# A change to a kernel

A Trainium2 kernel in raw Bass. Each change is traced through the code before it is run; then its result is given, and at the end why.

## The inputs

The reference program's inputs, by name, type and shape:

~~~text
x: float32 [32, 64, 256]
ctx_1024: float32 [32, 64, 128]
fside_BxSx2_0: float32 [32, 64, 2]
L0_xattn_Wq: float32 [256, 256]
L0_xattn_Wkv: float32 [128, 512]
L0_xattn_Wout: float32 [256, 256]
L0_xattn_bout: float32 [256]
L0_ffn_gamma: float32 [256]
L0_ffn_beta: float32 [256]
L0_ffn_mu: float32 [256, 16, 128]
L0_ffn_scale: float32 [1]
L0_ffn_W1: float32 [16, 256, 64]
L0_ffn_b1: float32 [16, 64]
L0_ffn_W2: float32 [16, 64, 256]
L0_ffn_b2: float32 [16, 256]
~~~

## The kernel

This version passes the check below. Parts that the changes do not touch are left out, as marked.

~~~python
import concourse.bass as bass
from concourse import mybir
from contextlib import ExitStack
F32 = mybir.dt.float32
F32R = mybir.dt.float32r
ALU = mybir.AluOpType
ACT = mybir.ActivationFunctionType
AX = mybir.AxisListType
P = 128
BATCH, SEQ, DIM, CDIM = 32, 64, 256, 128
TILES = BATCH * SEQ // P
KD = DIM // P
HEADS, HD = 32, 8
EXPERTS, SLOTS, HID = 16, 128, 64
ES = EXPERTS * SLOTS
BANK = 512
LN_EPS = 1e-5
L2_EPS = 1e-12
ROPE_FREQ = (1.0, 0.01)
SAFE = 80.0
GROUPS = 4
HC = HID + 1
def wait(eng, sem, value):
    if isinstance(value, int) and value <= 0:
        return
    eng.wait_ge(sem, value)
def build(nc, x, ctx_in, pos, Wq, Wkv, Wout, bout, gamma, beta, mu, scale, W1, b1, W2, b2, out):
    ctx = ExitStack()
    with ctx:
        def sb(name, *shape, dt=F32):
            return ctx.enter_context(nc.sbuf_tensor(name, list(shape), dt))
        def split(name, *shape):
            return sb(name + "_h", *shape, dt=F32R), sb(name + "_l", *shape, dt=F32R)
        def sem(name):
            return ctx.enter_context(nc.semaphore(name))
        ident = sb("ident", P, P)
        ones = sb("ones", P, P)
# ... lines 38 to 41 left out
        w12_raw = sb("w12_raw", P, 2, ES)
        w1 = split("w1", P, KD, EXPERTS * HID)
        w2 = split("w2", P, EXPERTS // 2, DIM)
        mu_ss = sb("mu_ss", P, EXPERTS)
        mu_r = sb("mu_r", P, 5, EXPERTS)
        b2s = sb("b2s", EXPERTS, DIM)
        boutb = sb("boutb", P, DIM)
# ... lines 49 to 58 left out
        xa = sb("xa", P, TILES, DIM)
        ctile = sb("ctile", P, 2, CDIM)
        st1 = sb("st1", P, TILES, 6)
        ln1 = sb("ln1", P, 8, TILES)
# ... lines 63 to 71 left out
        vb = sb("vb", P, 2, 2, 2, 272)
# ... lines 73 to 82 left out
        xlT = split("xlT", P, KD, P)
        eb = sb("eb", P, EXPERTS, SLOTS)
        es = sb("es", P, EXPERTS)
        rs = sb("rs", P, 2)
        rh = sb("rh", P, EXPERTS, 2)
        gT = split("gT", P, EXPERTS // 2, P)
        esT = sb("esT", EXPERTS, P)
        bank = [ctx.enter_context(nc.psum_tensor(f"bank{i}", [P, BANK], F32)) for i in range(8)]
        x_loaded = [sem("x_loaded0"), sem("x_loaded1")]
# ... lines 92 to 105 left out
        rope_ready = sem("rope_ready")
        musq_ready = sem("musq_ready")
        muss_ready = sem("muss_ready")
        mask_done = sem("mask_done")
        muss_step = sem("muss_step")
        muss_clamped = sem("muss_clamped")
        mur_step = sem("mur_step")
        mur_ready = sem("mur_ready")
# ... lines 114 to 124 left out
        st1_ready = sem("st1_ready")
        var1_step = sem("var1_step")
        var1_ready = sem("var1_ready")
        r1_step = sem("r1_step")
        r1_ready = sem("r1_ready")
# ... lines 130 to 136 left out
        v_filled = sem("v_filled")
        ropeab_done = sem("ropeab_done")
        qk_roped = sem("qk_roped")
        v_ready = sem("v_ready")
# ... lines 141 to 148 left out
        o_filled = sem("o_filled")
# ... lines 150 to 173 left out
        xw_ready = sem("xw_ready")
        eT_filled = sem("eT_filled")
        eT_act = sem("eT_act")
        eT_dve = sem("eT_dve")
# ... lines 178 to 187 left out
        rs_step = sem("rs_step")
# ... lines 189 to 191 left out
        x_d = x.rearrange("b s d -> (b s) d").rearrange("(t p) d -> p t d", p=P)
# ... lines 193 to 195 left out
        def row(v, n):
            return v.rearrange("(a d) -> a d", a=1).broadcast_to([P, n])
        PER = BANK // (2 * HC)
        HG = [range(i, min(i + PER, EXPERTS)) for i in range(0, EXPERTS, PER)]
        GG = [(HG[i][0], HG[min(i + 1, len(HG) - 1)][-1] + 1) for i in range(0, len(HG), 2)]
        HB = (4, 5, 3)
        def flat(t):
            return t[:].rearrange("p a b -> p (a b)")
        wqkv_raw = flat(pT)[:, 0:(KD + 2) * DIM].rearrange("p (k n) -> p k n", n=DIM)
        w1_raw, w2_raw = w12_raw[:, 0, :], w12_raw[:, 1, :]
        musq = [flat(eb), w12_raw[:, 0, :]]
        masked = flat(eb)
        diag = w12_raw[:, 1, :].rearrange("p (e s) -> p e s", s=P)
        mu_rb = flat(eb)
        eT = mu_raw[:, 0, :].rearrange("p (e s) -> p e s", s=P)
# ... lines 211 to 214 left out
        XW = EXPERTS * 2 * HC
        xw = w12f[:, 0:XW].rearrange("p (e c) -> p e c", c=2 * HC)
        yo = w12f[:, XW:XW + 2 * DIM].rearrange("p (a d) -> p a d", d=DIM)
# ... lines 218 to 222 left out
        def _(sp):
            def load_ctx(t, p):
                wait(sp, xT_filled, t - 1)
                sp.dma_start(ctile[:, p, :], ctx_d[:, t, :]).then_inc(ctx_loaded[p], 16)
            def store(t, p):
                sp.wait_ge(yo_ready, t + 1)
                sp.dma_start(out_d[:, t, :], yo[:, p, :]).then_inc(stored[p], 16)
            sp.dma_start(xa[:, 0:2, :], x_d[:, 0:2, :]).then_inc(x_loaded[0], 16)
            load_ctx(0, 0)
            sp.dma_start(wqkv_raw[:, 0:KD, :], Wq.rearrange("(k p) n -> p k n", p=P)).then_inc(wqkv_loaded, 16)
            sp.dma_start(wqkv_raw[:, KD:KD + 2, :], Wkv.rearrange("p (k n) -> p k n", k=2)).then_inc(wqkv_loaded, 16)
            sp.dma_start(posb[:], pos_d).then_inc(pos_loaded, 16)
            sp.dma_start(boutb[:], row(bout, DIM)).then_inc(small_loaded, 16)
            sp.dma_start(scaleb[:], row(scale, 1)).then_inc(small_loaded, 16)
            load_ctx(1, 1)
            sp.dma_start(xa[:, 2:TILES, :], x_d[:, 2:TILES, :]).then_inc(x_loaded[1], 16)
            sp.dma_start(wo[:], Wout.rearrange("(k p) n -> p k n", p=P)).then_inc(wo_loaded, 16)
            sp.dma_start(mu_raw[:], mu.rearrange("(k p) e s -> p k (e s)", p=P)).then_inc(mu_loaded, 16)
            with sp.Fori(1, 4) as i:
                for p in range(2):
                    load_ctx(i * 2 + p, p)
            sp.wait_ge(rb_filled, 4)
            for k in range(KD):
                sp.dma_start(w1_raw[:, k * 1024:(k + 1) * 1024].rearrange("p (e h) -> p e h", h=HID),
# ... lines 247 to 264 left out
        def _(pool):
# ... lines 266 to 274 left out
            def rsqrt(a, r, tmp, step, base):
                n = r.shape[1]
                g.tensor_tensor(tmp[0], a, mhalf[:, 0:n], ALU.pow).then_inc(step, 1)
                g.tensor_tensor(tmp[2], a, mhalf[:, 0:n], ALU.mult).then_inc(step, 1)
                pool.wait_ge(step, base + 1)
                g.tensor_tensor(tmp[1], tmp[0], tmp[0], ALU.mult).then_inc(step, 1)
                pool.wait_ge(step, base + 3)
                g.tensor_tensor(tmp[1], tmp[1], tmp[2], ALU.mult).then_inc(step, 1)
                pool.wait_ge(step, base + 4)
                g.tensor_tensor(tmp[1], tmp[1], threehalf[:, 0:n], ALU.add).then_inc(step, 1)
                pool.wait_ge(step, base + 5)
                return g.tensor_tensor(r, tmp[0], tmp[1], ALU.mult)
            def norm_x(t, p):
                g.tensor_tensor(xc[:, p, :], xa[:, t, :], ln1[:, 4, t].unsqueeze(1).broadcast_to([P, DIM]),
                                ALU.subtract).then_inc(xc_done, 1)
                pool.wait_ge(xc_done, t + 1)
                wait(pool, xT_filled, t - 1)
                g.tensor_tensor(xn[:, p, :], xc[:, p, :], ln1[:, 6, t].unsqueeze(1).broadcast_to([P, DIM]),
                                ALU.mult).then_inc(xn_ready, 1)
                g.tensor_tensor(xa[:, t, :], xa[:, t, :], boutb[:], ALU.add).then_inc(xb_ready, 1)
            def deviations(L, t0, t1, step, base, done):
                rsqrt(L[:, 5, t0:t1], L[:, 6, t0:t1], (L[:, 1, t0:t1], L[:, 3, t0:t1], L[:, 7, t0:t1]), step, base)\
                    .then_inc(done, 1)
            def split_pool(raw, halves, base, done):
                high, low = halves
                g.tensor_copy(high, raw).then_inc(split_step, 1)
                pool.wait_ge(split_step, base + 1)
                g.tensor_tensor(low, raw, high.bitcast(F32), ALU.subtract).then_inc(done, 1)
            pool.wait_ge(var1_ready, 1)
            deviations(ln1, 0, 2, r1_step, 0, r1_ready)
            pool.wait_ge(small_loaded, 32)
            pool.wait_ge(r1_ready, 1)
            for t in range(2):
                norm_x(t, t)
            pool.wait_ge(var1_ready, 2)
            deviations(ln1, 2, TILES, r1_step, 5, r1_ready)
            pool.wait_ge(r1_ready, 2)
            for t in range(2, 4):
                norm_x(t, t - 2)
            pool.wait_ge(muss_clamped, 1)
            R = [mu_r[:, i, :] for i in range(5)]
            rsqrt(R[0], R[1], (R[2], R[3], R[4]), mur_step, 0).then_inc(mur_ready, 1)
            pool.wait_ge(mur_ready, 1)
            g.tensor_tensor(diag, ident[:].unsqueeze(1).broadcast_to([P, EXPERTS, P]),
                            R[1].unsqueeze(2).broadcast_to([P, EXPERTS, P]), ALU.mult).then_inc(diag_ready, 1)
            with pool.Fori(2, 4) as i:
                for p in range(2):
# ... lines 322 to 347 left out
            def affine(t, p):
                pool.wait_ge(z_ready, t + 1)
                g.tensor_tensor(xl[:, p, :], xl[:, p, :], gammab, ALU.mult).then_inc(aff_step, 1)
                pool.wait_ge(aff_step, t + 1)
                g.tensor_tensor(xl[:, p, :], xl[:, p, :], betab, ALU.add).then_inc(xl_ready, 1)
            def row_scale(t, p):
                s = sm2[:, p, :]
                pool.wait_ge(ss_clamped, t + 1)
                rsqrt(s[:, 0:1], s[:, 3:4], (s[:, 1:2], s[:, 2:3], s[:, 4:5]), rn_step, t * 6).then_inc(rn_step, 1)
                pool.wait_ge(rn_step, t * 6 + 6)
                wait(pool, e_ready, (t - 1) * 4)
                g.tensor_tensor(rn[:, p:p + 1], s[:, 3:4], scaleb[:], ALU.mult).then_inc(rn_ready, 1)
# ... lines 360 to 375 left out
        def _(act):
# ... lines 377 to 379 left out
            act.wait_ge(wqkv_loaded, 32)
            a.copy(flat(wqkv[0]), flat(wqkv_raw)).then_inc(wqkv_step, 1)
            def exp_group(t, p, gr):
                act.wait_ge(sub_done, t * 4 + gr + 1)
                a.activation(pb[:, p, gr], pb[:, p, gr], ACT.Exp, scale=HD ** -0.5).then_inc(p_ready, 1)
            def pT_copy(t, gr):
                act.wait_ge(pT_filled, t * 4 + gr + 1)
                a.copy(pT[:, 4 * gr:4 * gr + 4, :].rearrange("p a b -> p (a b)"), bank[6 + gr % 2][:])\
                    .then_inc(pT_ready, 1)
            def v_copy(t, p):
                act.wait_ge(v_filled, t + 1)
                for b in range(2):
                    for j in range(2):
                        src = bank[5][64 * b:64 * b + 64, 0:DIM].rearrange(
                            "p (m r j d) -> p r m j d", m=8, r=2, j=2)[:, :, :, j, :]
                        dst = vb[64 * j:64 * j + 64, p, b, :, 0:256].rearrange(
                            "p r (m c) -> p r m c", c=32)[:, :, :, 8 * j:8 * j + 8]
                        a.copy(dst, src).then_inc(v_ready, 1)
            def kq_copy(t):
                for half in range(2):
                    act.wait_ge(kq_filled, t * 3 + half + 1)
                    a.copy(kT[:, half], bank[half][:].rearrange("p (j n) -> p j n", j=4)).then_inc(kq_ready, 1)
                act.wait_ge(kq_filled, t * 3 + 3)
                a.copy(qT[:], bank[2][:, 0:DIM].rearrange("p (j n) -> p j n", j=2)).then_inc(kq_ready, 1)
            def step(s, p, before=True, after=True):
                for gr in range(GROUPS):
                    if before:
                        pT_copy(s - 1, gr)
                    exp_group(s, p, gr)
                if after:
                    v_copy(s + 1, 1 - p)
                    kq_copy(s + 1)
            act.wait_ge(consts_dve, 5)
            v_copy(0, 0)
            kq_copy(0)
            step(0, 0, before=False)
            act.wait_ge(mu_loaded, 16)
            for k in range(KD):
                a.activation(musq[k], mu_raw[:, k, :], ACT.Square).then_inc(musq_ready, 1)
            step(1, 1)
            with act.Fori(1, 3) as i:
# ... lines 421 to 432 left out
            def sumsq(t, p):
                act.wait_ge(xl_ready, t + 1)
                a.activation(sq, xl[:, p, :], ACT.Square, accum_out=ss[:, p:p + 1]).then_inc(ss_ready, 1)
            def slot_exps(t, p):
                act.wait_ge(rn_ready, t + 1)
                wait(act, es_ready, t)
                for c in range(4):
                    act.wait_ge(l_filled, t * 4 + c + 1)
                    a.activation(eb[:, 4 * c:4 * c + 4, :].rearrange("p a b -> p (a b)"), bank[c % 2][:], ACT.Exp,
                                 scale=rn[:, p:p + 1], bias=nshift[:]).then_inc(e_ready, 1)
            def eT_copy(t):
                for gr in (0, 2):
                    act.wait_ge(eT_filled, t * 4 + gr + 1)
                    a.copy(eT[:, 4 * gr:4 * gr + 4, :].rearrange("p a b -> p (a b)"),
                           bank[(6, 7, 0, 1)[gr]][:]).then_inc(eT_act, 1)
            def gelus(t):
                for i, (e0, e1) in enumerate(GG):
                    act.wait_ge(hn_ready, t * len(HG) + min(2 * i + 2, len(HG)))
                    a.activation(hb[:, e0:e1], hb[:, e0:e1], ACT.Gelu).then_inc(h_ready, 1)
            def gT_high(t):
                for c in range(2):
                    act.wait_ge(g_filled, t * 2 + c + 1)
                    a.copy(gT[0][:, 4 * c:4 * c + 4, :].rearrange("p a b -> p (a b)"), bank[(3, 6)[c]][:])\
                        .then_inc(gT_split, 1)
            def ffn_step(s, p, last=False, sums=True):
                eT_copy(s)
                gelus(s)
                if not last:
                    slot_exps(s + 1, 1 - p)
                gT_high(s)
                if sums:
                    sumsq(s + 2, p)
# ... lines 465 to 475 left out
        def _(dve):
# ... lines 477 to 486 left out
            def moments(st, L, t0, t1, var_scale, var_bias, step, base, done):
                L = [L[:, i, t0:t1] for i in range(8)]
                st = [st[:, t0:t1, i] for i in range(6)]
                v.tensor_tensor(L[0], st[1], st[4], ALU.add).then_inc(step, 1)
                v.tensor_tensor(L[1], st[1], st[4], ALU.subtract).then_inc(step, 1)
                v.tensor_tensor(L[2], st[2], st[5], ALU.add).then_inc(step, 1)
                dve.wait_ge(step, base + 3)
                v.tensor_scalar(L[4], L[0], 0.5, None, ALU.mult).then_inc(step, 1)
                v.tensor_tensor(L[3], L[1], L[1], ALU.mult).then_inc(step, 1)
                dve.wait_ge(step, base + 5)
                v.tensor_scalar(L[3], L[3], DIM / 4.0, None, ALU.mult).then_inc(step, 1)
                dve.wait_ge(step, base + 6)
                v.tensor_tensor(L[2], L[2], L[3], ALU.add).then_inc(step, 1)
                dve.wait_ge(step, base + 7)
                v.tensor_scalar(L[5], L[2], var_scale / DIM, var_bias, ALU.mult, ALU.add).then_inc(done, 1)
            dve.wait_ge(x_loaded[0], 16)
            for t in range(2):
                v.bn_stats(st1[:, t, :], xa[:, t, :]).then_inc(st1_ready, 1)
            dve.wait_ge(st1_ready, 2)
            moments(st1, ln1, 0, 2, 1.0, LN_EPS, var1_step, 0, var1_ready)
            PI = 3.141592653589793
            PI32 = 3.1415925
            TURN_HI, ROUND = 6.28125, 12582912.0
            TURN_LO = 2 * PI - TURN_HI
            dve.wait_ge(pos_loaded, 16)
            for f in range(2):
                v.tensor_scalar(ang[:, 1, :, :, f], posb[:], ROPE_FREQ[f], None, ALU.mult).then_inc(ang_step, 1)
            dve.wait_ge(ang_step, 2)
            v.tensor_scalar(ang[:, 0], ang[:, 1], PI / 2, None, ALU.add).then_inc(ang_step, 1)
            dve.wait_ge(ang_step, 3)
            v.tensor_scalar(turns[:], ang[:], 1 / (2 * PI), ROUND, ALU.mult, ALU.add).then_inc(ang_step, 1)
# ... lines 518 to 526 left out
            dve.wait_ge(ang_step, 7)
            v.tensor_scalar(af, af, PI32, -PI32, ALU.min, ALU.max).then_inc(ang_ready, 1)
            def xT_copy(t):
                dve.wait_ge(xT_filled, t + 1)
                v.tensor_copy(flat(xT[0]), bank[5][:, 0:3 * P]).then_inc(xT_split, 1)
                dve.wait_ge(xT_split, t + 1)
                v.tensor_tensor(flat(xT[1]), bank[5][:, 0:3 * P], flat(xT[0]).bitcast(F32), ALU.subtract)\
                    .then_inc(xT_ready, 1)
            def rope(t):
                dve.wait_ge(qk_filled, t + 1)
                src = bank[4][:].rearrange("p (h c) -> p h c", c=8)
                v.tensor_tensor(ra[:], src, cosb[:, t, :].unsqueeze(1).broadcast_to([P, 64, 8]), ALU.mult)\
                    .then_inc(ropeab_done, 1)
                v.tensor_tensor(rb[:], src, sinb[:, t, :].unsqueeze(1).broadcast_to([P, 64, 8]), ALU.mult)\
                    .then_inc(ropeab_done, 1)
                dve.wait_ge(ropeab_done, t * 2 + 2)
                for e in range(2):
                    v.tensor_tensor(qr[:].rearrange("p (n e) -> p n e", e=2)[:, :, e],
                                    ra[:, 0:32].rearrange("p h (c e) -> p (h c) e", e=2)[:, :, e],
                                    rb[:, 0:32].rearrange("p h (c e) -> p (h c) e", e=2)[:, :, 1 - e],
                                    ALU.add).then_inc(qk_roped, 1)
                    for half in range(2):
                        dst = kz[:, half].rearrange("p (j r) -> p j r", j=4)[:, :, 0:128].rearrange(
                            "p j (g q) -> p j g q", q=32)[:, :, :, 0:8].rearrange(
                            "p j g (c e) -> p j g c e", e=2)[:, :, :, :, e]
                        ka, kb = (z[:, 32 + 16 * half:48 + 16 * half].rearrange(
                            "p (g j) (c e) -> p j g c e", j=4, e=2) for z in (ra, rb))
                        v.tensor_tensor(dst, ka[:, :, :, :, e], kb[:, :, :, :, 1 - e], ALU.add)\
                            .then_inc(qk_roped, 1)
            def softmax_max(t, gr):
                dve.wait_ge(s_filled, t * 4 + gr + 1)
                v.reduce_max(mx[:, gr, :], bank[gr][:].rearrange("p (h k) -> p h k", k=SEQ), AX.X)\
                    .then_inc(max_done, 1)
            def softmax_sub(t, p, gr):
                dve.wait_ge(max_done, t * 4 + gr + 1)
                v.tensor_tensor(pb[:, p, gr], bank[gr][:].rearrange("p (h k) -> p h k", k=SEQ),
                                mx[:, gr, :].unsqueeze(2).broadcast_to([P, 8, SEQ]), ALU.subtract)\
                    .then_inc(sub_done, 1)
            def softmax(t, p):
                softmax_max(t, 0)
                for gr in range(1, GROUPS):
                    softmax_max(t, gr)
                    softmax_sub(t, p, gr - 1)
                softmax_sub(t, p, GROUPS - 1)
            def normalise(t):
                dve.wait_ge(o_filled, t + 1)
                v.reciprocal(rc[:], bank[4][:, DIM:2 * DIM]).then_inc(rc_done, 1)
                dve.wait_ge(rc_done, t + 1)
                v.tensor_tensor(oT[:], bank[4][:, 0:DIM], rc[:], ALU.mult).then_inc(oT_ready, 1)
            def residual(t):
                dve.wait_ge(a_filled, t + 1)
                dve.wait_ge(xb_ready, t + 1)
                v.tensor_tensor(xa[:, t, :], bank[6][:, 0:DIM], xa[:, t, :], ALU.add).then_inc(x1_ready, 1)
                dve.wait_ge(x1_ready, t + 1)
                v.bn_stats(st2[:, t, :], xa[:, t, :]).then_inc(st2_ready, 1)
            def step(s, p, before=True, after=True, out=True):
                if after:
                    xT_copy(s + 1)
                if out:
                    residual(s - 2)
                softmax(s, p)
                if after:
                    rope(s + 1)
                if before:
                    normalise(s - 1)
            dve.wait_ge(wqkv_step, 1)
# ... lines 593 to 596 left out
            for e in range(2):
# ... lines 598 to 601 left out
                v.tensor_scalar(dst.rearrange("p t c f -> p (t c) f"), ang[:, 1].rearrange("p t c f -> p (t c) f"),
                                1.0 - 2.0 * e, None, ALU.mult).then_inc(rope_ready, 1)
            dve.wait_ge(rope_ready, 4)
            rope(0)
            dve.wait_ge(x_loaded[1], 16)
            with dve.Fori(2, TILES) as t:
                v.bn_stats(st1[:, t, :], xa[:, t, :]).then_inc(st1_ready, 1)
            dve.wait_ge(st1_ready, TILES)
            moments(st1, ln1, 2, TILES, 1.0, LN_EPS, var1_step, 7, var1_ready)
            dve.wait_ge(small_loaded, 32)
            v.tensor_scalar(nshift[:], scaleb[:], -1.0, None, ALU.mult).then_inc(shift_step, 1)
            dve.wait_ge(shift_step, 1)
            v.tensor_tensor(nshift[:], nshift[:], scaleb[:], ALU.min).then_inc(shift_step, 1)
            dve.wait_ge(shift_step, 2)
            v.tensor_scalar(nshift[:], nshift[:], SAFE, 0.0, ALU.add, ALU.min).then_inc(shift_ready, 1)
            step(0, 0, before=False, out=False)
            step(1, 1, out=False)
            for c in range(4):
                dve.wait_ge(muss_ready, c + 1)
                v.tensor_tensor(masked[:, c * BANK:(c + 1) * BANK].rearrange("p (e s) -> p e s", s=P), bank[6 + c % 2][:].rearrange("p (e s) -> p e s", s=P),
                                ident[:].unsqueeze(1).broadcast_to([P, 4, P]), ALU.mult).then_inc(mask_done, 1)
            dve.wait_ge(mask_done, 4)
            v.reduce_sum(mu_ss[:], masked.rearrange("p (e s) -> p e s", s=P), AX.X).then_inc(muss_step, 1)
            dve.wait_ge(muss_step, 1)
            v.tensor_scalar(mu_r[:, 0, :], mu_ss[:], L2_EPS * L2_EPS, None, ALU.max).then_inc(muss_clamped, 1)
            with dve.Fori(1, TILES // 2 - 1) as i:
                for p in range(2):
                    step(i * 2 + p, p)
# ... lines 630 to 633 left out
            def center(t, p):
                wait(dve, xlT_filled, t - 1)
                v.tensor_scalar(xl[:, p, :], xa[:, t, :], ln2[:, 4, t].unsqueeze(1), ln2[:, 6, t].unsqueeze(1),
                                ALU.subtract, ALU.mult).then_inc(z_ready, 1)
            def clamp(t, p):
                dve.wait_ge(ss_ready, t + 1)
                wait(dve, rn_ready, t - 1)
                v.tensor_scalar(sm2[:, p, 0:1], ss[:, p:p + 1], L2_EPS * L2_EPS, None, ALU.max)\
                    .then_inc(ss_clamped, 1)
            def xlT_copy(t):
                dve.wait_ge(xlT_filled, t + 1)
                v.tensor_copy(flat(xlT[0]), bank[2][:, 0:DIM]).then_inc(xlT_split, 1)
                dve.wait_ge(xlT_split, t + 1)
                v.tensor_tensor(flat(xlT[1]), bank[2][:, 0:DIM], flat(xlT[0]).bitcast(F32), ALU.subtract)\
                    .then_inc(xlT_ready, 1)
            def xw_copy(t):
                for c in range(2):
                    dve.wait_ge(xw_filled, t * 2 + c + 1)
                    for b in range(2):
                        rows = slice(64 * b, 64 * b + 64)
                        v.tensor_tensor(xw[rows, 8 * c:8 * c + 8, b * HC:b * HC + HID],
                                        bank[2 + c][rows].rearrange("p (e h) -> p e h", h=HID),
                                        b1b[rows, 8 * c:8 * c + 8, :], ALU.add).then_inc(xw_ready, 1)
            def eT_copy(t, gr):
                dve.wait_ge(eT_filled, t * 4 + gr + 1)
                v.tensor_copy(eT[:, 4 * gr:4 * gr + 4, :].rearrange("p a b -> p (a b)"), bank[(6, 7, 0, 1)[gr]][:])\
                    .then_inc(eT_dve, 1)
            def sums(t):
                wait(dve, esT_filled, t)
                dve.wait_ge(e_ready, t * 4 + 4)
                v.reduce_sum(es[:], eb[:], AX.X).then_inc(es_ready, 1)
                dve.wait_ge(es_ready, t + 1)
                v.reduce_sum(rs[:, 0:1], es[:], AX.X).then_inc(rs_step, 1)
                dve.wait_ge(rs_step, t * 2 + 1)
                v.reciprocal(rs[:, 1:2], rs[:, 0:1]).then_inc(rs_step, 1)
            def hidden(t):
                for i, gr in enumerate(HG):
                    n, e0 = len(gr), gr[0]
                    dve.wait_ge(h_filled, t * len(HG) + i + 1)
                    src = bank[HB[i % 3]][:, 0:n * 2 * HC].rearrange("p (n b c) -> p n b c", b=2, c=HC)
                    v.reciprocal(rh[:, e0:e0 + n, :], src[:, :, :, HID]).then_inc(rh_done, 1)
                    dve.wait_ge(rh_done, t * len(HG) + i + 1)
                    v.tensor_tensor(hb[:, e0:e0 + n], src[:, :, :, 0:HID],
                                    rh[:, e0:e0 + n, :].unsqueeze(3).broadcast_to([P, n, 2, HID]),
                                    ALU.mult).then_inc(hn_ready, 1)
            def gT_low(t):
                dve.wait_ge(esT_filled, t + 1)
                v.tensor_copy(esT[:], bank[7][0:EXPERTS, 0:P]).then_inc(esT_ready, 1)
                for c in range(2):
                    high, low = (h[:, 4 * c:4 * c + 4, :].rearrange("p a b -> p (a b)") for h in gT)
                    dve.wait_ge(gT_split, t * 2 + c + 1)
                    v.tensor_tensor(low, bank[(3, 6)[c]][:], high.bitcast(F32), ALU.subtract).then_inc(gT_ready, 1)
            def finish(t, p):
                dve.wait_ge(y_filled, t + 1)
                dve.wait_ge(rs_step, t * 2 + 2)
                if not isinstance(t, int) or t >= 2:
                    dve.wait_ge(stored[p], (t - p) * 8)
                v.scalar_tensor_tensor(out=yo[:, p, :], in0=bank[4][:, 0:DIM], scalar=rs[:, 1:2], in1=xa[:, t, :],
                                       op0=ALU.mult, op1=ALU.add).then_inc(yo_ready, 1)
            def ffn_step(s, p, last=False, ahead=True):
                if not last:
                    clamp(s + 1, 1 - p)
                xw_copy(s)
                eT_copy(s, 1)
                eT_copy(s, 3)
                hidden(s)
                if not last:
                    xlT_copy(s + 1)
                sums(s)
                if ahead:
                    center(s + 2, p)
                gT_low(s)
                finish(s, p)
            residual(TILES - 2)
            dve.wait_ge(r2_ready, 1)
            center(0, 0)
# ... lines 710 to 715 left out
            moments(st2, ln2, TILES - 2, TILES, 1 + LN_EPS, LN_EPS * LN_EPS, var_step, 7, var_ready)
            dve.wait_ge(wb_loaded, 64)
            dve.wait_ge(xw_const, 2)
            ffn_step(0, 0)
            ffn_step(1, 1)
            dve.wait_ge(r2_ready, 2)
            with dve.Fori(1, TILES // 2 - 1) as i:
# ... lines 723 to 727 left out
        def _(pe):
            mm = nc.tensor.matmul
            pe.wait_ge(consts_pool, 4)
            def mm3(o, a, b, first=True, last=True):
                mm(o, a[1], b[0], start=first, stop=False)
                mm(o, a[0], b[1], start=False, stop=False)
                return mm(o, a[0], b[0], start=False, stop=last)
            def transpose_x(t, p):
                pe.wait_ge(xn_ready, t + 1)
                pe.wait_ge(ctx_loaded[p], (t - p) * 8 + 16)
                wait(pe, v_ready, t * 4)
                for k in range(KD):
                    nc.tensor.transpose(bank[5][:, k * P:(k + 1) * P], xn[:, p, k * P:(k + 1) * P], ident[:])
                nc.tensor.transpose(bank[5][:, 2 * P:3 * P], ctile[:, p, :], ident[:]).then_inc(xT_filled, 1)
            def project_qk(t):
                pe.wait_ge(xT_ready, t + 1)
                wait(pe, oT_ready, t - 2)
                for k in range(KD):
                    mm3(bank[4][:, 0:DIM], [h[:, k, :] for h in xT], [h[:, k, :] for h in wqkv],
                        first=(k == 0), last=(k == KD - 1))
                mm3(bank[4][:, DIM:2 * DIM], [h[:, KD, :] for h in xT], [h[:, KD, :] for h in wqkv])\
                    .then_inc(qk_filled, 1)
            def project_v(t):
                mm3(bank[5][:, 0:DIM], [h[:, KD, :] for h in xT], [h[:, KD + 1, :] for h in wqkv])\
                    .then_inc(v_filled, 1)
            def transpose_kq(t):
                pe.wait_ge(qk_roped, t * 6 + 6)
                wait(pe, sub_done, t * 4)
                for half in range(2):
                    for j in range(4):
                        m = nc.tensor.transpose(bank[half][:, j * P:(j + 1) * P], kz[:, half, j * P:(j + 1) * P],
                                                ident[:])
                    m.then_inc(kq_filled, 1)
                for k in range(KD):
                    m = nc.tensor.transpose(bank[2][:, k * P:(k + 1) * P], qr[:, k * P:(k + 1) * P], ident[:])
                m.then_inc(kq_filled, 1)
            def logits(t):
                pe.wait_ge(kq_ready, t * 3 + 3)
                wait(pe, sub_done, t * 4)
                for g0 in (0, 2):
                    for half in range(2):
                        for b in range(2):
                            for g in (g0, g0 + 1):
                                rows, cols = slice(32 * g, 32 * g + 32), slice(64 * b, 64 * b + 64)
                                m = mm(bank[g][cols, 256 * half:256 * half + 256].rearrange("p (j n) -> p j n", j=4),
                                       qT[rows, half, cols], kT[rows, half, :, cols], start=True, stop=True)
                                if half and b:
                                    m.then_inc(s_filled, 1)
            def transpose_p(t, p):
                for gr in range(GROUPS):
                    pe.wait_ge(p_ready, t * 4 + gr + 1)
                    if gr == 0:
                        wait(pe, x1_ready, t)
                    if gr >= 2:
                        pe.wait_ge(pT_ready, t * 4 + gr - 1)
                    for i in range(4):
                        m = nc.tensor.transpose(bank[6 + gr % 2][:, i * P:(i + 1) * P],
                                                pb[:, p, gr, 2 * i:2 * i + 2, :].rearrange("p h k -> p (h k)"),
                                                ident[:])
                    m.then_inc(pT_filled, 1)
            def attend(t, p, roped=True):
                pe.wait_ge(pT_ready, t * 4 + 4)
                pe.wait_ge(v_ready, t * 4 + 4)
                if roped:
                    pe.wait_ge(ropeab_done, t * 2 + 6)
                else:
                    pe.wait_ge(oT_ready, t)
                for half in range(2):
                    for b in range(2):
                        for what in range(2):
                            for r in range(2):
                                for g in range(GROUPS):
                                    m_ = half * GROUPS + g
                                    c = 256 * r + 32 * m_
                                    lhs = hone[:, r, :] if what else \
                                        vb[:, p, b].rearrange("p r c -> p (r c)")[:, c:c + 32]
                                    c = what * DIM + half * P + b * 64
                                    m = mm(bank[4][32 * g:32 * g + 32, c:c + 64], lhs,
                                           pT[:, 4 * g + 2 * half + r, b * 64:b * 64 + 64],
                                           start=(r == 0), stop=(r == 1))
                m.then_inc(o_filled, 1)
            def project_out(t):
                pe.wait_ge(oT_ready, t + 1)
                for k in range(KD):
                    m = mm(bank[6][:, 0:DIM], oT[:, k * P:(k + 1) * P], wo[:, k, :], start=(k == 0), stop=(k == KD - 1))
                m.then_inc(a_filled, 1)
            def step(s, p, before=True, after=True, out=True):
                if after:
                    transpose_x(s + 1, 1 - p)
                if out:
                    project_out(s - 2)
                logits(s)
                if before:
                    transpose_p(s - 1, 1 - p)
                if after:
                    project_qk(s + 1)
                if before:
                    attend(s - 1, 1 - p, roped=after)
                if after:
                    project_v(s + 1)
                    transpose_kq(s + 1)
            transpose_x(0, 0)
            pe.wait_ge(wqkv_ready, 1)
# ... lines 831 to 833 left out
            step(0, 0, before=False, out=False)
            step(1, 1, out=False)
            pe.wait_ge(musq_ready, 2)
            for c in range(4):
                if c >= 2:
                    pe.wait_ge(mask_done, c - 1)
                for k in range(KD):
                    m = mm(bank[6 + c % 2][:], ones[:], musq[k][:, c * BANK:(c + 1) * BANK],
                           start=(k == 0), stop=(k == KD - 1))
                m.then_inc(muss_ready, 1)
            pe.wait_ge(mask_done, 4)
            pe.wait_ge(wo_loaded, 16)
            with pe.Fori(1, 3) as i:
                for p in range(2):
# ... lines 848 to 862 left out
            attend(TILES - 1, 1, roped=False)
            def transpose_xl(t, p):
                pe.wait_ge(xl_ready, t + 1)
                for k in range(KD):
                    m = nc.tensor.transpose(bank[2][:, k * P:(k + 1) * P], xl[:, p, k * P:(k + 1) * P], ident[:])
                m.then_inc(xlT_filled, 1)
            def slot_logits(t):
                pe.wait_ge(xlT_ready, t + 1)
                for c in range(4):
                    if c < 2:
                        wait(pe, (eT_act, eT_dve)[c], t * 2)
                    else:
                        pe.wait_ge(e_ready, t * 4 + c - 1)
                    for k in range(KD):
                        m = mm3(bank[c % 2][:], [h[:, k, :] for h in xlT],
                                [h[:, k, c * BANK:(c + 1) * BANK] for h in mun], first=(k == 0), last=(k == KD - 1))
                    m.then_inc(l_filled, 1)
            def expand(t):
                for c in range(2):
                    for k in range(KD):
                        m = mm3(bank[2 + c][:], [h[:, k, :] for h in xlT],
                                [h[:, k, c * BANK:(c + 1) * BANK] for h in w1], first=(k == 0), last=(k == KD - 1))
                    m.then_inc(xw_filled, 1)
            def transpose_e(t):
                for gr in range(4):
                    pe.wait_ge(e_ready, t * 4 + gr + 1)
                    for i in range(4):
                        m = nc.tensor.transpose(bank[(6, 7, 0, 1)[gr]][:, i * P:(i + 1) * P], eb[:, 4 * gr + i, :],
                                                ident[:])
                    m.then_inc(eT_filled, 1)
            def dispatch(t):
                pe.wait_ge(xw_ready, t * 4 + 4)
                for i, gr in enumerate(HG):
                    if i == 0:
                        wait(pe, yo_ready, t)
                    if i >= 3:
                        pe.wait_ge(hn_ready, t * len(HG) + i - 2)
                    for n, e in enumerate(gr):
                        m = mm(bank[HB[i % 3]][:, n * 2 * HC:(n + 1) * 2 * HC], eb[:, e, :], xw[:, e, :],
                               start=True, stop=True)
                    m.then_inc(h_filled, 1)
            def combine(t):
                pe.wait_ge(es_ready, t + 1)
                pe.wait_ge(eT_act, t * 2 + 2)
                pe.wait_ge(eT_dve, t * 2 + 2)
                nc.tensor.transpose(bank[7][0:EXPERTS, 0:P], es[:], ident[:]).then_inc(esT_filled, 1)
                pe.wait_ge(h_ready, t * len(GG) + len(GG))
                for c in range(2):
                    for i in range(4):
                        for b in range(2):
                            for r in range(2):
                                e = 8 * c + 2 * i + r
                                m = mm((bank[3], bank[6])[c][64 * r:64 * r + 64, i * P + b * 64:i * P + b * 64 + 64],
                                       hb[:, e, b, :], eT[:, e, b * 64:b * 64 + 64], start=True, stop=True)
                    m.then_inc(g_filled, 1)
            def contract(t):
                pe.wait_ge(esT_ready, t + 1)
                mm(bank[4][:, 0:DIM], esT[:], b2s[:], start=True, stop=False)
                for i in range(EXPERTS // 2):
                    pe.wait_ge(gT_ready, t * 2 + i // 4 + 1)
                    m = mm3(bank[4][:, 0:DIM], [h[:, i, :] for h in gT], [h[:, i, :] for h in w2],
                            first=False, last=(i == EXPERTS // 2 - 1))
                m.then_inc(y_filled, 1)
            def ffn_step(s, p, last=False):
                expand(s)
                transpose_e(s)
                dispatch(s)
                if not last:
                    transpose_xl(s + 1, 1 - p)
                    slot_logits(s + 1)
                combine(s)
                contract(s)
# ... lines 935 to 949 left out
_INS = ['x', 'ctx_1024', 'fside_BxSx2_0', 'L0_xattn_Wq', 'L0_xattn_Wkv', 'L0_xattn_Wout', 'L0_xattn_bout',
        'L0_ffn_gamma', 'L0_ffn_beta', 'L0_ffn_mu', 'L0_ffn_scale', 'L0_ffn_W1', 'L0_ffn_b1', 'L0_ffn_W2',
        'L0_ffn_b2']
def kernel(**inputs):
# ... lines 954 to 959 left out
    for name in _INS:
        a = _np.ascontiguousarray(inputs[name])
        arrays[f"in_{name}"] = a
        args.append(nc.dram_tensor(f"in_{name}", a.shape, _mybir.dt.from_np(a.dtype), kind="ExternalInput").ap())
    out = nc.dram_tensor("out", (BATCH, SEQ, DIM), F32, kind="ExternalOutput").ap()
# ... lines 965 to 968 left out
~~~

## The check

Each version is built for the chip and then run in the instruction-level simulator with its race detector on. The run must end, and the outputs must be finite and agree with the reference within bounds. A version can fail by a data race, a semaphore race, a deadlock, NaN or inf, wrong values, a read of memory that it has not written, or a refusal by the build. The simulator fills memory that was never written with NaN and refuses most reads of bytes that still belong to an earlier tile. The race detector takes semaphore waits and drains, with what follows from them, as order. Queue order serves between TensorE's matmuls and transposes, except in the row-tile case below; on another engine it does not order a compute instruction's write after an earlier compute instruction's read, whatever the distance. It also counts as data races, when nothing orders them, two engines on one PSUM bank and 32-partition quadrant, reads included; two matmuls from different row tiles of one tiling mode into one bank and quadrant; and two Pool instructions in which different Q7 cores both read or both write the same 16 partitions, the cores being counted from each operand's start partition. A wait on an engine's compute instruction covers its earlier compute instructions. Most reads of SBUF or PSUM bytes last written under another tensor's name are refused, padding included.

## Change 1, to the kernel above

~~~diff
--- before.py
+++ after.py
@@ -13,6 +13,7 @@
 HEADS, HD = 32, 8
 EXPERTS, SLOTS, HID = 16, 128, 64
 ES = EXPERTS * SLOTS
+AHEAD = 4
 BANK = 512
 LN_EPS = 1e-5
 L2_EPS = 1e-12
@@ -42,7 +43,6 @@
         w12_raw = sb("w12_raw", P, 2, ES)
         w1 = split("w1", P, KD, EXPERTS * HID)
         w2 = split("w2", P, EXPERTS // 2, DIM)
-        mu_ss = sb("mu_ss", P, EXPERTS)
         mu_r = sb("mu_r", P, 5, EXPERTS)
         b2s = sb("b2s", EXPERTS, DIM)
         boutb = sb("boutb", P, DIM)
@@ -83,7 +83,7 @@
         xlT = split("xlT", P, KD, P)
         eb = sb("eb", P, EXPERTS, SLOTS)
         es = sb("es", P, EXPERTS)
-        rs = sb("rs", P, 2)
+        rs = sb("rs", P, 2, 2)
         rh = sb("rh", P, EXPERTS, 2)
         gT = split("gT", P, EXPERTS // 2, P)
         esT = sb("esT", EXPERTS, P)
@@ -106,8 +106,6 @@
         rope_ready = sem("rope_ready")
         musq_ready = sem("musq_ready")
         muss_ready = sem("muss_ready")
-        mask_done = sem("mask_done")
-        muss_step = sem("muss_step")
         muss_clamped = sem("muss_clamped")
         mur_step = sem("mur_step")
         mur_ready = sem("mur_ready")
@@ -204,7 +202,6 @@
         wqkv_raw = flat(pT)[:, 0:(KD + 2) * DIM].rearrange("p (k n) -> p k n", n=DIM)
         w1_raw, w2_raw = w12_raw[:, 0, :], w12_raw[:, 1, :]
         musq = [flat(eb), w12_raw[:, 0, :]]
-        masked = flat(eb)
         diag = w12_raw[:, 1, :].rearrange("p (e s) -> p e s", s=P)
         mu_rb = flat(eb)
         eT = mu_raw[:, 0, :].rearrange("p (e s) -> p e s", s=P)
@@ -227,7 +224,7 @@
             def store(t, p):
                 sp.wait_ge(yo_ready, t + 1)
                 sp.dma_start(out_d[:, t, :], yo[:, p, :]).then_inc(stored[p], 16)
-            sp.dma_start(xa[:, 0:2, :], x_d[:, 0:2, :]).then_inc(x_loaded[0], 16)
+            sp.dma_start(xa[:, 0:AHEAD, :], x_d[:, 0:AHEAD, :]).then_inc(x_loaded[0], 16)
             load_ctx(0, 0)
             sp.dma_start(wqkv_raw[:, 0:KD, :], Wq.rearrange("(k p) n -> p k n", p=P)).then_inc(wqkv_loaded, 16)
             sp.dma_start(wqkv_raw[:, KD:KD + 2, :], Wkv.rearrange("p (k n) -> p k n", k=2)).then_inc(wqkv_loaded, 16)
@@ -235,7 +232,7 @@
             sp.dma_start(boutb[:], row(bout, DIM)).then_inc(small_loaded, 16)
             sp.dma_start(scaleb[:], row(scale, 1)).then_inc(small_loaded, 16)
             load_ctx(1, 1)
-            sp.dma_start(xa[:, 2:TILES, :], x_d[:, 2:TILES, :]).then_inc(x_loaded[1], 16)
+            sp.dma_start(xa[:, AHEAD:TILES, :], x_d[:, AHEAD:TILES, :]).then_inc(x_loaded[1], 16)
             sp.dma_start(wo[:], Wout.rearrange("(k p) n -> p k n", p=P)).then_inc(wo_loaded, 16)
             sp.dma_start(mu_raw[:], mu.rearrange("(k p) e s -> p k (e s)", p=P)).then_inc(mu_loaded, 16)
             with sp.Fori(1, 4) as i:
@@ -301,16 +298,14 @@
                 pool.wait_ge(split_step, base + 1)
                 g.tensor_tensor(low, raw, high.bitcast(F32), ALU.subtract).then_inc(done, 1)
             pool.wait_ge(var1_ready, 1)
-            deviations(ln1, 0, 2, r1_step, 0, r1_ready)
+            deviations(ln1, 0, AHEAD, r1_step, 0, r1_ready)
             pool.wait_ge(small_loaded, 32)
             pool.wait_ge(r1_ready, 1)
-            for t in range(2):
-                norm_x(t, t)
+            for t in range(AHEAD):
+                norm_x(t, t % 2)
             pool.wait_ge(var1_ready, 2)
-            deviations(ln1, 2, TILES, r1_step, 5, r1_ready)
+            deviations(ln1, AHEAD, TILES, r1_step, 5, r1_ready)
             pool.wait_ge(r1_ready, 2)
-            for t in range(2, 4):
-                norm_x(t, t - 2)
             pool.wait_ge(muss_clamped, 1)
             R = [mu_r[:, i, :] for i in range(5)]
             rsqrt(R[0], R[1], (R[2], R[3], R[4]), mur_step, 0).then_inc(mur_ready, 1)
@@ -388,6 +383,7 @@
                     .then_inc(pT_ready, 1)
             def v_copy(t, p):
                 act.wait_ge(v_filled, t + 1)
+                wait(act, o_filled, t - 1)
                 for b in range(2):
                     for j in range(2):
                         src = bank[5][64 * b:64 * b + 64, 0:DIM].rearrange(
@@ -402,9 +398,12 @@
                 act.wait_ge(kq_filled, t * 3 + 3)
                 a.copy(qT[:], bank[2][:, 0:DIM].rearrange("p (j n) -> p j n", j=2)).then_inc(kq_ready, 1)
             def step(s, p, before=True, after=True):
-                for gr in range(GROUPS):
-                    if before:
+                for gr in (0, 1):
+                    exp_group(s, p, gr)
+                if before:
+                    for gr in range(GROUPS):
                         pT_copy(s - 1, gr)
+                for gr in (2, 3):
                     exp_group(s, p, gr)
                 if after:
                     v_copy(s + 1, 1 - p)
@@ -500,10 +499,10 @@
                 dve.wait_ge(step, base + 7)
                 v.tensor_scalar(L[5], L[2], var_scale / DIM, var_bias, ALU.mult, ALU.add).then_inc(done, 1)
             dve.wait_ge(x_loaded[0], 16)
-            for t in range(2):
+            for t in range(AHEAD):
                 v.bn_stats(st1[:, t, :], xa[:, t, :]).then_inc(st1_ready, 1)
-            dve.wait_ge(st1_ready, 2)
-            moments(st1, ln1, 0, 2, 1.0, LN_EPS, var1_step, 0, var1_ready)
+            dve.wait_ge(st1_ready, AHEAD)
+            moments(st1, ln1, 0, AHEAD, 1.0, LN_EPS, var1_step, 0, var1_ready)
             PI = 3.141592653589793
             PI32 = 3.1415925
             TURN_HI, ROUND = 6.28125, 12582912.0
@@ -532,13 +531,14 @@
                 dve.wait_ge(xT_split, t + 1)
                 v.tensor_tensor(flat(xT[1]), bank[5][:, 0:3 * P], flat(xT[0]).bitcast(F32), ALU.subtract)\
                     .then_inc(xT_ready, 1)
-            def rope(t):
+            def rope_products(t):
                 dve.wait_ge(qk_filled, t + 1)
                 src = bank[4][:].rearrange("p (h c) -> p h c", c=8)
                 v.tensor_tensor(ra[:], src, cosb[:, t, :].unsqueeze(1).broadcast_to([P, 64, 8]), ALU.mult)\
                     .then_inc(ropeab_done, 1)
                 v.tensor_tensor(rb[:], src, sinb[:, t, :].unsqueeze(1).broadcast_to([P, 64, 8]), ALU.mult)\
                     .then_inc(ropeab_done, 1)
+            def rope_sums(t):
                 dve.wait_ge(ropeab_done, t * 2 + 2)
                 for e in range(2):
                     v.tensor_tensor(qr[:].rearrange("p (n e) -> p n e", e=2)[:, :, e],
@@ -562,12 +562,11 @@
                 v.tensor_tensor(pb[:, p, gr], bank[gr][:].rearrange("p (h k) -> p h k", k=SEQ),
                                 mx[:, gr, :].unsqueeze(2).broadcast_to([P, 8, SEQ]), ALU.subtract)\
                     .then_inc(sub_done, 1)
-            def softmax(t, p):
-                softmax_max(t, 0)
-                for gr in range(1, GROUPS):
+            def softmax(t, p, g0):
+                for gr in (g0, g0 + 1):
                     softmax_max(t, gr)
-                    softmax_sub(t, p, gr - 1)
-                softmax_sub(t, p, GROUPS - 1)
+                for gr in (g0, g0 + 1):
+                    softmax_sub(t, p, gr)
             def normalise(t):
                 dve.wait_ge(o_filled, t + 1)
                 v.reciprocal(rc[:], bank[4][:, DIM:2 * DIM]).then_inc(rc_done, 1)
@@ -584,9 +583,12 @@
                     xT_copy(s + 1)
                 if out:
                     residual(s - 2)
-                softmax(s, p)
+                softmax(s, p, 0)
                 if after:
-                    rope(s + 1)
+                    rope_products(s + 1)
+                softmax(s, p, 2)
+                if after:
+                    rope_sums(s + 1)
                 if before:
                     normalise(s - 1)
             dve.wait_ge(wqkv_step, 1)
@@ -602,12 +604,8 @@
                 v.tensor_scalar(dst.rearrange("p t c f -> p (t c) f"), ang[:, 1].rearrange("p t c f -> p (t c) f"),
                                 1.0 - 2.0 * e, None, ALU.mult).then_inc(rope_ready, 1)
             dve.wait_ge(rope_ready, 4)
-            rope(0)
-            dve.wait_ge(x_loaded[1], 16)
-            with dve.Fori(2, TILES) as t:
-                v.bn_stats(st1[:, t, :], xa[:, t, :]).then_inc(st1_ready, 1)
-            dve.wait_ge(st1_ready, TILES)
-            moments(st1, ln1, 2, TILES, 1.0, LN_EPS, var1_step, 7, var1_ready)
+            rope_products(0)
+            rope_sums(0)
             dve.wait_ge(small_loaded, 32)
             v.tensor_scalar(nshift[:], scaleb[:], -1.0, None, ALU.mult).then_inc(shift_step, 1)
             dve.wait_ge(shift_step, 1)
@@ -616,14 +614,15 @@
             v.tensor_scalar(nshift[:], nshift[:], SAFE, 0.0, ALU.add, ALU.min).then_inc(shift_ready, 1)
             step(0, 0, before=False, out=False)
             step(1, 1, out=False)
-            for c in range(4):
-                dve.wait_ge(muss_ready, c + 1)
-                v.tensor_tensor(masked[:, c * BANK:(c + 1) * BANK].rearrange("p (e s) -> p e s", s=P), bank[6 + c % 2][:].rearrange("p (e s) -> p e s", s=P),
-                                ident[:].unsqueeze(1).broadcast_to([P, 4, P]), ALU.mult).then_inc(mask_done, 1)
-            dve.wait_ge(mask_done, 4)
-            v.reduce_sum(mu_ss[:], masked.rearrange("p (e s) -> p e s", s=P), AX.X).then_inc(muss_step, 1)
-            dve.wait_ge(muss_step, 1)
-            v.tensor_scalar(mu_r[:, 0, :], mu_ss[:], L2_EPS * L2_EPS, None, ALU.max).then_inc(muss_clamped, 1)
+            dve.wait_ge(x_loaded[1], 16)
+            with dve.Fori(AHEAD // 4, TILES // 4) as i:
+                for u in range(4):
+                    v.bn_stats(st1[:, i * 4 + u, :], xa[:, i * 4 + u, :]).then_inc(st1_ready, 1)
+            dve.wait_ge(st1_ready, TILES)
+            moments(st1, ln1, AHEAD, TILES, 1.0, LN_EPS, var1_step, 7, var1_ready)
+            dve.wait_ge(muss_ready, 1)
+            v.tensor_scalar(mu_r[:, 0, :], bank[6][:, 0:EXPERTS], L2_EPS * L2_EPS, None, ALU.max)\
+                .then_inc(muss_clamped, 1)
             with dve.Fori(1, TILES // 2 - 1) as i:
                 for p in range(2):
                     step(i * 2 + p, p)
@@ -658,14 +657,14 @@
                 dve.wait_ge(eT_filled, t * 4 + gr + 1)
                 v.tensor_copy(eT[:, 4 * gr:4 * gr + 4, :].rearrange("p a b -> p (a b)"), bank[(6, 7, 0, 1)[gr]][:])\
                     .then_inc(eT_dve, 1)
-            def sums(t):
+            def sums(t, p):
                 wait(dve, esT_filled, t)
                 dve.wait_ge(e_ready, t * 4 + 4)
                 v.reduce_sum(es[:], eb[:], AX.X).then_inc(es_ready, 1)
                 dve.wait_ge(es_ready, t + 1)
-                v.reduce_sum(rs[:, 0:1], es[:], AX.X).then_inc(rs_step, 1)
+                v.reduce_sum(rs[:, p, 0:1], es[:], AX.X).then_inc(rs_step, 1)
                 dve.wait_ge(rs_step, t * 2 + 1)
-                v.reciprocal(rs[:, 1:2], rs[:, 0:1]).then_inc(rs_step, 1)
+                v.reciprocal(rs[:, p, 1:2], rs[:, p, 0:1]).then_inc(rs_step, 1)
             def hidden(t):
                 for i, gr in enumerate(HG):
                     n, e0 = len(gr), gr[0]
@@ -688,21 +687,22 @@
                 dve.wait_ge(rs_step, t * 2 + 2)
                 if not isinstance(t, int) or t >= 2:
                     dve.wait_ge(stored[p], (t - p) * 8)
-                v.scalar_tensor_tensor(out=yo[:, p, :], in0=bank[4][:, 0:DIM], scalar=rs[:, 1:2], in1=xa[:, t, :],
+                v.scalar_tensor_tensor(out=yo[:, p, :], in0=bank[4][:, 0:DIM], scalar=rs[:, p, 1:2], in1=xa[:, t, :],
                                        op0=ALU.mult, op1=ALU.add).then_inc(yo_ready, 1)
             def ffn_step(s, p, last=False, ahead=True):
                 if not last:
                     clamp(s + 1, 1 - p)
                 xw_copy(s)
-                eT_copy(s, 1)
-                eT_copy(s, 3)
-                hidden(s)
                 if not last:
                     xlT_copy(s + 1)
-                sums(s)
+                eT_copy(s, 3)
+                eT_copy(s, 1)
+                hidden(s)
                 if ahead:
                     center(s + 2, p)
                 gT_low(s)
+                if not last:
+                    sums(s + 1, 1 - p)
                 finish(s, p)
             residual(TILES - 2)
             dve.wait_ge(r2_ready, 1)
@@ -716,6 +716,7 @@
             moments(st2, ln2, TILES - 2, TILES, 1 + LN_EPS, LN_EPS * LN_EPS, var_step, 7, var_ready)
             dve.wait_ge(wb_loaded, 64)
             dve.wait_ge(xw_const, 2)
+            sums(0, 0)
             ffn_step(0, 0)
             ffn_step(1, 1)
             dve.wait_ge(r2_ready, 2)
@@ -817,14 +818,15 @@
                 if out:
                     project_out(s - 2)
                 logits(s)
+                if after:
+                    project_qk(s + 1)
                 if before:
                     transpose_p(s - 1, 1 - p)
                 if after:
-                    project_qk(s + 1)
+                    project_v(s + 1)
                 if before:
                     attend(s - 1, 1 - p, roped=after)
                 if after:
-                    project_v(s + 1)
                     transpose_kq(s + 1)
             transpose_x(0, 0)
             pe.wait_ge(wqkv_ready, 1)
@@ -834,14 +836,12 @@
             step(0, 0, before=False, out=False)
             step(1, 1, out=False)
             pe.wait_ge(musq_ready, 2)
-            for c in range(4):
-                if c >= 2:
-                    pe.wait_ge(mask_done, c - 1)
+            for e in range(EXPERTS):
                 for k in range(KD):
-                    m = mm(bank[6 + c % 2][:], ones[:], musq[k][:, c * BANK:(c + 1) * BANK],
+                    m = mm(bank[6][:, e:e + 1], musq[k][:, e * SLOTS:(e + 1) * SLOTS], ones[:, 0:1],
                            start=(k == 0), stop=(k == KD - 1))
-                m.then_inc(muss_ready, 1)
-            pe.wait_ge(mask_done, 4)
+            m.then_inc(muss_ready, 1)
+            pe.wait_ge(muss_clamped, 1)
             pe.wait_ge(wo_loaded, 16)
             with pe.Fori(1, 3) as i:
                 for p in range(2):
@@ -863,6 +863,7 @@
             attend(TILES - 1, 1, roped=False)
             def transpose_xl(t, p):
                 pe.wait_ge(xl_ready, t + 1)
+                wait(pe, xw_ready, t * 4 - 2)
                 for k in range(KD):
                     m = nc.tensor.transpose(bank[2][:, k * P:(k + 1) * P], xl[:, p, k * P:(k + 1) * P], ident[:])
                 m.then_inc(xlT_filled, 1)
@@ -870,7 +871,7 @@
                 pe.wait_ge(xlT_ready, t + 1)
                 for c in range(4):
                     if c < 2:
-                        wait(pe, (eT_act, eT_dve)[c], t * 2)
+                        wait(pe, (eT_act, eT_dve)[c], (t * 2, t * 2 - 1)[c])
                     else:
                         pe.wait_ge(e_ready, t * 4 + c - 1)
                     for k in range(KD):
@@ -926,9 +927,10 @@
             def ffn_step(s, p, last=False):
                 expand(s)
                 transpose_e(s)
+                if not last:
+                    transpose_xl(s + 1, 1 - p)
                 dispatch(s)
                 if not last:
-                    transpose_xl(s + 1, 1 - p)
                     slot_logits(s + 1)
                 combine(s)
                 contract(s)
~~~

### Trace

1. Diff in order.
- Constant `AHEAD = 4`; `mu_ss`, `masked`, `mask_done`, `muss_step` go; `rs` becomes `[P, 2, 2]`.
- SP: `xa` arrives as tiles 0..3 on `x_loaded[0]` and 4..15 on `x_loaded[1]`.
- Pool: `deviations` over 0..4 and 4..16; `norm_x` for 0..3 before the second one.
- ACT: `v_copy` gains a wait on `o_filled`; `step` runs exp 0,1, all `pT_copy`, exp 2,3.
- DVE: first moments over 4 tiles; `rope` split; softmax in two halves; late bn_stats moved after step 1; mu clamp reads bank 6.
- DVE ffn: `sums` one tile ahead with `rs[:, p]`; `xlT_copy` earlier; eT groups 3 then 1.
- PE: `project_qk` before `transpose_p`, `project_v` before `attend`; muss as 16 one-column groups in bank 6; `transpose_xl` before `dispatch`; new threshold for bank 1.

2. Startup counts. DVE waits `x_loaded[0]` 16, makes 4 `st1_ready`, waits 4. `moments` increments `var1_step` 3+2+1+1 = 7 times, so the later base 7 still fits. The loop `Fori(1, 4)` with u = 0..3 covers tiles 4..15; 12 increments bring `st1_ready` to 16 = TILES. On Pool, `rsqrt` makes 5 `r1_step` increments before its last multiply, so base 5 fits. Pool reads `xa` tiles 2 and 3 after `var1_ready` 1, which follows the DVE wait on the four-tile load.

3. Can `norm_x(2, 0)` overwrite `xc[:, 0]` while `norm_x(0, 0)` still reads it? The old separator `r1_ready` 2 now comes later. Between the two stands `pool.wait_ge(xc_done, 2)` of `norm_x(1, 1)`, met by a subtract issued after the multiply of tile 0; a wait on it covers that multiply. For tile 3, the wait `xc_done` 3 covers the multiply of tile 1. `xn` slots: tile 2 waits `xT_filled` 1, tile 3 waits 2. The `xa` add follows the wait on the subtract that read the same tile.

4. Does Pool now block something? `norm_x(3, 1)` needs `xT_filled` 2, from `transpose_x(1, 1)` in PE step 0, which needs `v_ready` 4 and `xn_ready` 2. Neither needs later Pool work. `var1_ready` 2 comes after DVE step 1, which needs only tiles up to 2. No cycle is found here.

5. muss. `mm(bank[6][:, e:e + 1], musq[k][:, e*128:...], ones[:, 0:1])` has K=128, M=128, N=1, all F32, with a 4-byte PSUM column. It yields the sum over dims at [slot, e], what the identity mask used to extract. Could the start of group e+1 damage group e? The Trainium skill's PSUM page says `first_mm` clears bits and not data over the bank; each group finishes both k before the next starts, so finished columns stay. Bank 6 was last read by `pT_copy(0, 2)`, and PE `attend(0)` waited `pT_ready` 4. DVE reads after `muss_ready` 1, the increment of the last matmul; PE goes on after `muss_clamped` 1. The printed uses of `mask_done` are all removed with it. Later writes to `eb` and `w12_raw` are partly in left-out lines; the printed w1 load waits `rb_filled` 4, set by later PE work.

6. Attention on PE, step s: bank 4. `project_qk(s+1)` waits `oT_ready` s-1, so `normalise(s-2)` has read the last attend result. `attend(s-1)` waits `ropeab_done` (s-1)*2+6 = 2s+4; `rope_products(s+1)` brings exactly (s+1)*2+2 = 2s+4. For s = 1: 6, the products of tiles 0, 1, 2. In the last step, `roped=False` waits `oT_ready` 14, `normalise(13)`.

7. Bank 5 and `vb`. `project_v(s+1)` overwrites transposed x after `xT_ready` s+2, awaited by `project_qk`. `v_copy(s+1)` writes `vb[:, 1-p]`, read by `attend(s-1)`, which no longer precedes `project_v`. The new `wait(act, o_filled, t - 1)` with t = s+1 demands s, which is `attend(s-1)`. For t = 0 and 1 it is skipped and both slots are unread; t = 2 demands 1.

8. Banks 6, 7, `pT` and `pb`. `transpose_p(s-1)` waits `x1_ready` s-1, so `residual(s-2)` has read bank 6. `pT_copy` waits `pT_filled`, whose transposes follow `attend(s-2)` on PE. `softmax_sub(s)` writes `pb[:, p]` after `s_filled` from logits(s), behind `transpose_p(s-2)`.

9. DVE halves. Each sub waits its own `max_done` count. Reuse of `mx` is ordered: logits(t) waited `sub_done` 4t, then `s_filled` leads to the max. `ra`/`rb` reuse: `qk_filled` for t follows `transpose_kq(t-1)`, which waited `qk_roped` t*6. That same chain protects `qr` and `kz` from the PE reads. `transpose_kq(s+1)` waits `sub_done` 4(s+1) before banks 0..2.

10. Is there a cycle in step s, say 5? DVE: xT_copy(6), residual(3), softmax 0,1, products(6), softmax 2,3, sums(6), normalise(4). PE: transpose_x(6), out(3), logits(5), qk(6), transpose_p(4), v(6), attend(4), kq(6). ACT: exp 0,1, pT_copy(4), exp 2,3, v_copy(6), kq_copy(6). PE reaches qk(6) with DVE's xT_copy and normalise(3); products follow; ACT's first exps need only subs 0,1; `pT_copy` follows transpose_p(4); attend(4) follows the products; v_copy(6) follows attend(4). Each wait points to work that can already proceed.

11. ffn banks. `transpose_xl(s+1)` writes bank 2 after `xw_ready` 4(s+1)-2 = 4s+2; the first two increments of `xw_copy(s)` are the c = 0 reads of bank 2. At t = 0 it is -2, skipped. `xlT_copy(s+1)` overwrites `xlT` after `xlT_filled` s+2, behind `expand(s)`. DVE copies eT group 3 (bank 1) first, so `eT_dve` 2s+1 frees bank 1, the threshold t*2-1 at t = s+1. Bank 7 still waits 2s+2 in `combine`.

12. `sums` ahead. `sums(s+1)` needs `esT_filled` s+1, already awaited by `gT_low(s)`, and `e_ready` 4s+8 from `slot_exps(s+1)`, which ACT runs before `gT_high(s)`. `eb` overwrite by `slot_exps(s+1)` waits `es_ready` s+1, the sum of tile s, and `l_filled`, behind `dispatch(s)`. `finish(s, p)` reads `rs[:, p, 1:2]` while tile s+1 writes the other slot; its wait 2s+2 is the reciprocal of tile s.

13. Can `sums(s+2)` overwrite `rs[:, p]` under the read in `finish(s, p)`? Queue order would not serve. Between them `hidden(s+1)` waits `rh_done` on a reciprocal issued after `finish(s)`; that covers it. Last trips: tile 14 calls `sums(15, 1)`, tile 15 none: 16 sums in all.

14. `sums(0, 0)` stands before `ffn_step(0, 0)` and needs `e_ready` 4. The DVE prelude is partly left out. The old `xw_copy(0)` already needed `expand(0)`, behind `slot_logits(0)` with its wait `e_ready` 2, so clamp(0) and xlT_copy(0) must precede; old clamp(1) needs center(1) earlier too. The remaining exps need only `l_filled` 3 and 4.

15. Weighing: no fault was found in the printed lines. The riskiest access is the earlier write of `vb` by `v_copy`, closed by `wait(act, o_filled, t - 1)`; next is bank 1 in `slot_logits`, closed by the swapped eT order. What remains is in left-out prelude and rb lines. The forecast is a pass.

Verdict before the run: it passes the check (chance of passing: 88 in 100).

### Result

The version passed the check.

## Why change 1 passed

A near version failed with a data race:

~~~text
RaceCondition: Single-core race (core 0)
READ(vb) without proper synchronization with prior op WRITE(vb) which is Activation instruction #29, but this READ is only synchronized with Activation instructions through #28.
Prior Instruction I-623 : ACT TensorCopy wait:S[v_filled]>=3 out=[dt.float32@vb_set:[[2176, 64], [272, 2], [32, 8], [1, 8]]] in=[dt.float32@bank5_set:[[512, 64], [16, 2], [32, 8], [1, 8]]]  update:S[v_ready]++1
[cut]
~~~

From that version to this one:

~~~diff
--- before.py
+++ after.py
@@ -384,4 +384,5 @@
             def v_copy(t, p):
                 act.wait_ge(v_filled, t + 1)
+                wait(act, o_filled, t - 1)
                 for b in range(2):
                     for j in range(2):
@@ -403,9 +404,8 @@
                     for gr in range(GROUPS):
                         pT_copy(s - 1, gr)
-                if after:
-                    v_copy(s + 1, 1 - p)
                 for gr in (2, 3):
                     exp_group(s, p, gr)
                 if after:
+                    v_copy(s + 1, 1 - p)
                     kq_copy(s + 1)
             act.wait_ge(consts_dve, 5)
~~~

The weak place is `vb`. The PE `step` now issues `project_v(s + 1)` before `attend(s - 1, ...)`, so `v_filled` can rise while that attend still has to read the slot `v_copy(s + 1, 1 - p)` overwrites. In the kernel before the change, the attend was issued before `project_v`, so `v_filled` itself covered the reads.

The new line `wait(act, o_filled, t - 1)` restores the order. With t = s + 1 it asks for s completed attends, the last being `attend(s - 1)`. For t = 2 it asks for 1, which is `attend(0)`.

The near version lacks that wait and issues `v_copy` before the exps of groups 2 and 3. Its message names an ACT copy with `v_filled` >= 3, so t = 2, writing `vb`. The reader is not printed; likely it is a matmul of `attend(0)`. Its waits on `pT_ready` 4 and `v_ready` 4 reach back to the last `pT_copy`, likely Activation #28, and #29 is likely the first copy of `v_copy(2)`.

Both the position and the wait differ. By the code only the wait orders the pair, since the exps do not depend on the attend. The late position without the wait: not run. The rule, from the check's text, is that a read and a write on two engines need an order through semaphores.

The trace in hindsight. The forecast was right. Step 7 decided it: it saw that the attend "no longer precedes `project_v`" and closed the reuse with the `o_filled` wait, at the right count, t = 2 demanding 1. The near run confirms this risk at that same t. Step 5 on the later writes of `eb` and `w12_raw` (including what sets `rb_filled`), step 14 on the DVE prelude before `sums(0, 0)`, and the tail calls in steps 6 and 13 rested on left-out lines. The pass settles those for the simulator and its race detector, the bank 1 threshold and the `rs` slots included, but settles nothing about the chip.

To carry over. When a producer matmul is moved ahead of the last reader of a double-buffered slot, check whether the copy that refills the slot relied on the old order through its fill semaphore, and whether a wait on that reader's completion replaces it with the right count.
